# Prologue reordering: squared weights moved to the scalar engine, block 1's input transposes delayed, and tensor-engine weight waits moved to first use

A Trainium2 kernel in raw Bass, reviewed for correctness before it was run.

## The reference

~~~python
import numpy as np
import jax
import jax.numpy as jnp
def _softmax(x, axis=-1):
    return jax.nn.softmax(x, axis=axis)
def _gelu(x):
    return jax.nn.gelu(x, approximate=True)
def _silu(x):
    return jax.nn.silu(x)
def _sigmoid(x):
    return jax.nn.sigmoid(x)
def _layernorm(x, axis=-1, eps=1e-05):
    m = jnp.mean(x, axis=axis, keepdims=True)
    v = jnp.var(x, axis=axis, keepdims=True)
    return (x - m) / jnp.sqrt(v + eps)
def _scatter_add(tgt, idx, src, axis=0):
    return tgt.at[idx].add(src)
def _segment_sum(src, seg, n):
    return jax.ops.segment_sum(src, seg, n)
kernel_name = 'mk_cond_resid_d2_seqx_r2_fda650'
def setup_inputs(seed: int=0):
    np.random.seed(seed)
    _w = jnp.asarray
    def _rec_inputs():
        import jax
        import jax.numpy as jnp
        _rk = jax.random.key(seed)
        x = -0.000125 + 0.9999 * jax.random.normal(jax.random.fold_in(_rk, 1), (32, 512, 512), jnp.float32)
        _lenS = 512 - jax.random.randint(jax.random.fold_in(_rk, 7), (32,), 0, max(1, 512 // 4) + 1, jnp.int32)
        _lenS2 = 512 - jax.random.randint(jax.random.fold_in(_rk, 8), (32,), 0, max(1, 512 // 4) + 1, jnp.int32)
        cond_1024 = 0.00513981 + 1.0024 * jax.random.normal(jax.random.fold_in(_rk, 11), (32, 512), jnp.float32)
        return (x, cond_1024)
    x, cond_1024 = _rec_inputs()
    def _L0_cond_setup():
        import jax, jax.numpy as jnp
        import numpy as np
        IN_FEATURES = 512
        OUT_FEATURES = 512
        BATCH = 32
        SEQ = 512
        EPS = 1e-08
        key = jax.random.key(seed)
        k1, k2, k3 = jax.random.split(key, 3)
        Efou = jax.random.normal(k1, (BATCH, SEQ, IN_FEATURES), dtype=jnp.float32)
        y = jax.random.normal(k2, (BATCH, IN_FEATURES), dtype=jnp.float32)
        weight = jax.random.normal(k3, (IN_FEATURES, OUT_FEATURES), dtype=jnp.float32)
        return {'Efou': Efou, 'y': y, 'weight': weight}
    _L0_cond_all = _L0_cond_setup()
    _L0_cond_in = {k: v for k, v in _L0_cond_all.items() if k in ('weight',)}
    del _L0_cond_all
    def _L1_cond_setup():
        import jax, jax.numpy as jnp
        import numpy as np
        N, T, D, H = (64, 256, 512, 512)
        key = jax.random.key(seed)
        k1, k2, k3, k4 = jax.random.split(key, 4)
        x = jax.random.normal(k1, (N, T, D), dtype=jnp.float32)
        h0 = jax.random.normal(k2, (N, H), dtype=jnp.float32)
        Wx = jax.random.normal(k3, (D, H), dtype=jnp.float32) / jnp.sqrt(jnp.float32(D))
        Wh = jax.random.normal(k4, (H, H), dtype=jnp.float32) / jnp.sqrt(jnp.float32(H))
        b = jnp.zeros((H,), dtype=jnp.float32)
        return {'x': x, 'h0': h0, 'Wx': Wx, 'Wh': Wh, 'b': b}
    _L1_cond_all = _L1_cond_setup()
    _L1_cond_in = {k: v for k, v in _L1_cond_all.items() if k in ('Wx', 'Wh', 'b')}
    del _L1_cond_all
    return {'x': x, 'cond_1024': cond_1024, 'L0_cond_weight': _L0_cond_in['weight'], 'L1_cond_Wx': _L1_cond_in['Wx'], 'L1_cond_Wh': _L1_cond_in['Wh'], 'L1_cond_b': _L1_cond_in['b']}
def reference(x, cond_1024, L0_cond_weight, L1_cond_Wx, L1_cond_Wh, L1_cond_b):
    import jax
    import jax.numpy as jnp
    def _L0_cond_ref(Efou, y, weight):
        import jax, jax.numpy as jnp
        import numpy as np
        IN_FEATURES = 512
        OUT_FEATURES = 512
        BATCH = 32
        SEQ = 512
        EPS = 1e-08
        scale = 1.0 / np.sqrt(np.float32(weight.shape[0]))
        ys = y * scale
        d = jax.lax.rsqrt(jnp.einsum('bi,io->bo', ys * ys, weight * weight) + EPS)
        out = jnp.einsum('bsi,io->bso', Efou * ys[:, None, :], weight) * d[:, None, :]
        return out
    def _L1_cond_ref(x, h0, Wx, Wh, b):
        import jax, jax.numpy as jnp
        import numpy as np
        N, T, D, H = (64, 256, 512, 512)
        xw = jnp.einsum('ntd,dh->nth', x, Wx) + b
        def step(prev_h, xw_t):
            next_h = jnp.tanh(xw_t + prev_h @ Wh)
            return (next_h, next_h)
        _, hs = jax.lax.scan(step, h0, jnp.swapaxes(xw, 0, 1))
        return jnp.swapaxes(hs, 0, 1)
    x = x + _L0_cond_ref(x, cond_1024, L0_cond_weight)
    x = x + _L1_cond_ref(x, cond_1024, L1_cond_Wx, L1_cond_Wh, L1_cond_b)
    return x
_drawn_inputs = setup_inputs
def setup_inputs(seed=0):
    import zlib
    import numpy as np
    out = dict(_drawn_inputs(seed))
    spreads = {'L1_cond_b': (0.0, 0.1)}
    factors = {}
    for name, (base, spread) in spreads.items():
        noise = np.random.default_rng([zlib.crc32(name.encode()), seed]).standard_normal(out[name].shape)
        drawn = base * np.exp(spread * noise) if base else spread * noise
        out[name] = jnp.asarray(drawn.astype(out[name].dtype))
    for name, factor in factors.items():
        out[name] = (out[name] * factor).astype(out[name].dtype)
    return out
~~~

## The kernel before

This version passed the check below.

~~~python
from contextlib import ExitStack
import concourse.bass as bass
from concourse import mybir
F32 = mybir.dt.float32
F32R = mybir.dt.float32r
ALU = mybir.AluOpType
ACT = mybir.ActivationFunctionType
G = 32
NJ = 4
NC = 4
STEPS = 16
QT = 4
NQ = STEPS // QT
DMA = 16
EPS = 1e-8
def build(nc, x, cond, w0, wx, wh, bias, out):
    B, SEQ, D = x.shape
    assert B == G and D == NJ * 128 and SEQ % (2 * STEPS) == 0
    NB = SEQ // STEPS
    COLS = STEPS * B
    HALF = B * QT
    SCALE = 1.0 / float(D) ** 0.5
    x_rows = x.rearrange("b t (j c) -> j b t c", j=NJ)
    out_rows = out.rearrange("b t (j c) -> j b t c", j=NJ)
    cond_rows = cond.rearrange("b (j c) -> j b c", j=NJ)
    def weight_rows(w):
        return w.rearrange("(j k p) n -> j p k n", j=NJ, k=NC)
    with ExitStack() as ctx:
        def sb(name, shape, dt=F32):
            return ctx.enter_context(nc.sbuf_tensor(name, shape, dt))
        def bank(name):
            return ctx.enter_context(nc.psum_tensor(name, [128, 512], F32))
        def sem(name):
            return ctx.enter_context(nc.semaphore(name))
        w0_hi = sb("w0_hi", [128, NC, NC, 128], F32R)
        w0_lo = sb("w0_lo", [128, NC, NC, 128], F32R)
        wx_hi = sb("wx_hi", [128, NC, NC, 128], F32R)
        wx_lo = sb("wx_lo", [128, NC, NC, 128], F32R)
        wh_sb = sb("wh_sb", [128, NC, D])
        cond_r = sb("cond_r", [128, 128])
        ys = sb("ys", [128, NC, B])
        ys2 = sb("ys2", [128, NC, B])
        dem = sb("dem", [128, NC, B])
        dem_s = sb("dem_s", [128, 128])
        dem_0 = sb("dem_0", [128, 128])
        dem_q = sb("dem_q", [128, 128])
        table_probe = sb("table_probe", [128, 2])
        bias_r = sb("bias_r", [128, 128])
        bias_t = sb("bias_t", [128, NC, G])
        x_in = sb("x_in", [128, 2, STEPS, 128])
        x_t = sb("x_t", [128, 2, NC, STEPS, B])
        xs = sb("xs", [128, 2, STEPS, B])
        xs_hi = sb("xs_hi", [128, NC, COLS], F32R)
        xs_lo = sb("xs_lo", [128, NC, COLS], F32R)
        yd = sb("yd", [128, 2, STEPS, B])
        x1_t = sb("x1_t", [128, 2, NC, STEPS, B])
        x1_hi = sb("x1_hi", [128, NC, COLS], F32R)
        x1_lo = sb("x1_lo", [128, NC, COLS], F32R)
        xwb_t = sb("xwb_t", [128, 2, COLS])
        xwb = sb("xwb", [128, 2, STEPS, 128])
        h_r = sb("h_r", [128, 2, 128])
        h_t = sb("h_t", [128, STEPS, NC, B])
        o_t = sb("o_t", [128, 2, QT * 128])
        o_r = sb("o_r", [128, NQ, QT, 128])
        w0_raw = x1_t[:, 1].rearrange("p k t b -> p k (t b)")
        wx_raw = xwb[:, 0].rearrange("p (k t) c -> p k (t c)", k=NC)
        w0_sq = xwb[:, 1].rearrange("p (k t) c -> p k (t c)", k=NC)
        z = [bank(f"z{i}") for i in range(2)]
        y_ps = [bank(f"y_ps{i}") for i in range(2)]
        xw_ps = [bank(f"xw_ps{i}") for i in range(4)]
        cond_in = sem("cond_in")
        bias_in = sem("bias_in")
        w0_in = sem("w0_in")
        wx_in = sem("wx_in")
        wh_in = sem("wh_in")
        bias_clear = sem("bias_clear")
        probe_clear = sem("probe_clear")
        probe_rooted = sem("probe_rooted")
        cond_turned = sem("cond_turned")
        ys_done = sem("ys_done")
        dem_step = sem("dem_step")
        w0_squared = sem("w0_squared")
        dem_summed = sem("dem_summed")
        dem_root = sem("dem_root")
        w0_hi_done = sem("w0_hi_done")
        w0_lo_done = sem("w0_lo_done")
        wx_hi_done = sem("wx_hi_done")
        wx_lo_done = sem("wx_lo_done")
        bias_done = sem("bias_done")
        x_loaded = [sem(f"x_loaded{i}") for i in range(2)]
        x_turned = sem("x_turned")
        xs_scaled = sem("xs_scaled")
        xs_hi_done = sem("xs_hi_done")
        xs_lo_done = sem("xs_lo_done")
        y_done = sem("y_done")
        yd_done = sem("yd_done")
        x1_done = sem("x1_done")
        x1_hi_done = sem("x1_hi_done")
        x1_lo_done = sem("x1_lo_done")
        xw_done = sem("xw_done")
        xwb_done = sem("xwb_done")
        xwb_turned = sem("xwb_turned")
        z_product = sem("z_product")
        z_summed = sem("z_summed")
        h_done = sem("h_done")
        h_turned = sem("h_turned")
        o_summed = sem("o_summed")
        o_turned = sem("o_turned")
        o_stored = [sem(f"o_stored{q}") for q in range(NQ)]
        def blk(n, k=0):
            return (n[0], n[1] + k)
        def par(n):
            return n[1] % 2
        def upto(rate, n, c):
            return 2 * rate * n[0] + (rate * n[1] + c)
        def pairs(n):
            return n[0] + n[1] // 2
        def exists(n):
            return not isinstance(n[0], int) or 0 <= 2 * n[0] + n[1] < NB
        def is_block_0(n):
            return isinstance(n[0], int) and 2 * n[0] + n[1] == 0
        def y_bank(m, c):
            return xw_ps[c] if is_block_0(m) and c >= 2 else y_ps[c % 2]
        def is_early(m, what):
            return is_block_0(m) and what in (scale_x, xs_low, sum_x1, x1_low) or \
                is_block_0(blk(m, -1)) and what in (scale_x, xs_low)
        def wait(eng, semaphore, count):
            if not isinstance(count, int) or count > 0:
                eng.wait_ge(semaphore, count)
        def schedule(eng, window, first=-2, tail=2):
            for n in range(first, 2):
                window((0, n))
            with eng.Fori(1, (NB - tail) // 2) as i:
                for k in range(2):
                    window((i, k))
            for n in range(NB - tail, NB):
                window((0, n))
        def scale_x(eng, m, c):
            if c == 0:
                eng.wait_ge(x_turned, upto(NQ, m, NQ))
            wait(eng, xs_lo_done, upto(NC, m, c - 1))
            eng.tensor_tensor(xs[:, c % 2], x_t[:, par(m), c],
                              ys[:, c:c + 1, :].broadcast_to([128, STEPS, B]), ALU.mult).then_inc(xs_scaled, 1)
        def xs_low(eng, m, c):
            eng.wait_ge(xs_hi_done, upto(NC, m, c + 1))
            eng.tensor_tensor(xs_lo[:, c], xs[:, c % 2].rearrange("p t b -> p (t b)"),
                              xs_hi[:, c].bitcast(F32), ALU.subtract).then_inc(xs_lo_done, 1)
        def sum_x1(eng, m, c):
            eng.wait_ge(yd_done, upto(NC, m, c + 1))
            if c == 0:
                wait(eng, o_summed, upto(NQ, m, -NQ))
            eng.tensor_tensor(x1_t[:, par(m), c], yd[:, c % 2], x_t[:, par(m), c],
                              ALU.add).then_inc(x1_done, 1)
        def x1_low(eng, m, c):
            eng.wait_ge(x1_hi_done, upto(NC, m, c + 1))
            eng.tensor_tensor(x1_lo[:, c], x1_t[:, par(m), c].rearrange("p t b -> p (t b)"),
                              x1_hi[:, c].bitcast(F32), ALU.subtract).then_inc(x1_lo_done, 1)
        def weight_low(eng, k, raw, hi, lo, hi_done, lo_done):
            eng.wait_ge(hi_done, k + 1)
            eng.tensor_tensor(lo[:, k].rearrange("p c (j i) -> p c j i", j=NJ),
                              raw[:, k].rearrange("p (j c i) -> p c j i", j=NJ, c=NC),
                              hi[:, k].bitcast(F32).rearrange("p c (j i) -> p c j i", j=NJ),
                              ALU.subtract).then_inc(lo_done, 1)
        block = ctx.enter_context(nc.Block())
        @block.sync
        def _(sp):
            def load(m):
                if not exists(m):
                    return
                wait(sp, x_turned, upto(NQ, m, -NQ))
                start = 2 * STEPS * m[0] + STEPS * m[1]
                for j in range(NJ):
                    sp.dma_start(x_in[G * j:G * j + G, par(m)],
                                 x_rows[j][:, bass.ds(start, STEPS), :]).then_inc(x_loaded[par(m)], DMA)
            def store(m, q):
                if not exists(m):
                    return
                wait(sp, o_turned, upto(NQ, m, q + 1))
                start = 2 * STEPS * m[0] + (STEPS * m[1] + QT * q)
                for j in range(NJ):
                    sp.dma_start(out_rows[j][:, bass.ds(start, QT), :],
                                 o_r[G * j:G * j + G, q]).then_inc(o_stored[q], DMA)
            for j in range(NJ):
                sp.dma_start(cond_r[G * j:G * j + G, :], cond_rows[j]).then_inc(cond_in, DMA)
            load((0, 0))
            sp.wait_ge(x_loaded[0], NJ * DMA)
            for j in range(NJ):
                sp.dma_start(wx_raw[G * j:G * j + G], weight_rows(wx)[j]).then_inc(wx_in, DMA)
            sp.wait_ge(bias_clear, 1)
            sp.dma_start(bias_r[0:128:G, :], bias.rearrange("(j c) -> j c", j=NJ)).then_inc(bias_in, DMA)
            def window(n):
                load(blk(n, 3))
                if is_block_0(blk(n, 2)):
                    for j in range(NJ):
                        sp.dma_start(wh_sb[G * j:G * j + G], weight_rows(wh)[j]).then_inc(wh_in, DMA)
                store(blk(n, -1), NQ - 1)
                for q in range(NQ - 1):
                    store(n, q)
            schedule(sp, window, tail=4)
            store((0, NB - 1), NQ - 1)
            for q in range(NQ):
                sp.wait_ge(o_stored[q], NJ * DMA * NB)
        @block.scalar
        def _(act):
            act.wait_ge(probe_clear, 1)
            nc.scalar.activation(table_probe[:, 0:1], table_probe[:, 0:1], ACT.Sqrt).then_inc(probe_rooted, 1)
            for j in range(NJ):
                act.dma_start(w0_raw[G * j:G * j + G], weight_rows(w0)[j]).then_inc(w0_in, DMA)
            def split_weight(raw, hi, done):
                for k in range(NC):
                    nc.scalar.activation(hi[:, k].rearrange("p c (j i) -> p c j i", j=NJ),
                                         raw[:, k].rearrange("p (j c i) -> p c j i", j=NJ, c=NC),
                                         ACT.Copy).then_inc(done, 1)
            def tanh(n, t):
                act.wait_ge(z_summed, upto(STEPS, n, t + 1))
                nc.scalar.activation(h_r[:, t % 2], z[t % 2][:, 0:128], ACT.Tanh).then_inc(h_done, 1)
            def xs_high(m, c):
                act.wait_ge(xs_scaled, upto(NC, m, c + 1))
                if c == 0:
                    wait(act, y_done, upto(NC, m, 0))
                nc.scalar.activation(xs_hi[:, c], xs[:, c % 2].rearrange("p t b -> p (t b)"),
                                     ACT.Copy).then_inc(xs_hi_done, 1)
            def x1_high(m, c):
                act.wait_ge(x1_done, upto(NC, m, c + 1))
                if c == 0:
                    wait(act, xw_done, upto(NC, m, 0))
                nc.scalar.activation(x1_hi[:, c], x1_t[:, par(m), c].rearrange("p t b -> p (t b)"),
                                     ACT.Copy).then_inc(x1_hi_done, 1)
            def add_bias(m, c):
                act.wait_ge(xw_done, upto(NC, m, c + 1))
                wait(act, xwb_turned, upto(NC, m, c - 1))
                nc.scalar.activation(xwb_t[:, c % 2], xw_ps[c][:, :], ACT.Identity,
                                     bias=bias_t[:, c, 0:1]).then_inc(xwb_done, 1)
            def window(n):
                ahead, next_ = blk(n, 2), blk(n, 1)
                fills = {1: [(x1_high, next_, 0)], 3: [(x1_high, next_, 1)], 5: [(x1_high, next_, 2)],
                         7: [(x1_high, next_, 3)], 9: [(xs_high, ahead, 0)],
                         10: [(add_bias, next_, 0), (xs_high, ahead, 1)],
                         11: [(add_bias, next_, 1), (xs_high, ahead, 2)],
                         12: [(add_bias, next_, 2), (xs_high, ahead, 3)],
                         14: [(add_bias, next_, 3)]}
                for t in range(STEPS):
                    if exists(n):
                        tanh(n, t)
                    for what, m, c in fills.get(t, []):
                        if exists(m):
                            what(m, c)
            act.wait_ge(w0_in, NJ * DMA)
            split_weight(w0_raw, w0_hi, w0_hi_done)
            for c in range(NC):
                xs_high((0, 0), c)
            act.wait_ge(wx_in, NJ * DMA)
            split_weight(wx_raw, wx_hi, wx_hi_done)
            act.wait_ge(dem_step, 1)
            nc.scalar.activation(dem_0[:, :], dem_s[:, :], ACT.Sqrt).then_inc(dem_root, 1)
            act.wait_ge(probe_rooted, 1)
            nc.scalar.activation(table_probe[:, 1:2], table_probe[:, 0:1], ACT.Tanh)
            act.wait_ge(bias_done, 1)
            schedule(act, window, first=-1)
        @block.gpsimd
        def _(pool):
            def sum_out(pool, m, q):
                pool.wait_ge(h_turned, upto(STEPS, m, QT * q + QT + 1))
                wait(pool, o_turned, upto(NQ, m, q - 1))
                nc.gpsimd.tensor_tensor(
                    o_t[:, q % 2].rearrange("p (t c b) -> p c t b", t=QT, c=NC),
                    h_t[:, QT * q:QT * q + QT].rearrange("p t c b -> p c t b"),
                    x1_t[:, par(m), :, QT * q:QT * q + QT, :], ALU.add).then_inc(o_summed, 1)
            def window(n):
                ahead, next_, last = blk(n, 2), blk(n, 1), blk(n, -1)
                order = [(sum_out, last, 3), (sum_x1, next_, 0), (x1_low, next_, 0), (sum_x1, next_, 1),
                         (x1_low, next_, 1), (sum_out, n, 0), (sum_x1, next_, 2), (x1_low, next_, 2),
                         (sum_x1, next_, 3), (x1_low, next_, 3), (scale_x, ahead, 0), (scale_x, ahead, 1),
                         (sum_out, n, 1), (xs_low, ahead, 0), (scale_x, ahead, 2), (xs_low, ahead, 1),
                         (scale_x, ahead, 3), (xs_low, ahead, 2), (xs_low, ahead, 3), (sum_out, n, 2)]
                for what, m, c in order:
                    if exists(m) and not (is_early(m, what)):
                        what(pool, m, c)
            for k in range(NC):
                weight_low(pool, k, w0_raw, w0_hi, w0_lo, w0_hi_done, w0_lo_done)
            for k in range(NC):
                weight_low(pool, k, wx_raw, wx_hi, wx_lo, wx_hi_done, wx_lo_done)
            pool.wait_ge(ys_done, 1)
            schedule(pool, window, first=-1)
            sum_out(pool, (0, NB - 1), NQ - 1)
        @block.vector
        def _(dve):
            def turn_x(m, q):
                if q == 0:
                    dve.wait_ge(x_loaded[par(m)], 1 * (NJ * DMA * (pairs(m) + 1)))
                    wait(dve, x1_done, upto(NC, m, -NC))
                nc.vector.transpose(
                    x_t[:, par(m), :, QT * q:QT * q + QT, :].rearrange("p c t b -> p t c b"),
                    x_in[:, par(m), QT * q:QT * q + QT, :]).then_inc(x_turned, 1)
            def scale_y(m, c):
                dve.wait_ge(y_done, upto(NC, m, c + 1))
                bank = y_bank(m, c)
                wait(dve, x1_done, upto(NC, m, c - 1))
                nc.vector.tensor_tensor(yd[:, c % 2], bank[:, :].rearrange("p (t b) -> p t b", b=B),
                                        dem[:, c:c + 1, :].broadcast_to([128, STEPS, B]), ALU.mult).then_inc(yd_done, 1)
            def turn_xwb(m, c):
                dve.wait_ge(xwb_done, upto(NC, m, c + 1))
                nc.vector.transpose(xwb[:, par(m), :, G * c:G * c + G],
                                    xwb_t[:, c % 2].rearrange("p (t b) -> p t b", b=B)).then_inc(xwb_turned, 1)
            def turn_out(m, q):
                dve.wait_ge(o_summed, upto(NQ, m, q + 1))
                wait(dve, o_stored[q], upto(NJ * DMA, m, 0))
                nc.vector.transpose(o_r[:, q].rearrange("p t c -> p (t c)"),
                                    o_t[:, q % 2]).then_inc(o_turned, 1)
            def chain(n, t):
                dve.wait_ge(z_product, upto(STEPS, n, t + 1))
                if t == 0:
                    dve.wait_ge(xwb_turned, upto(NC, n, NC))
                nc.vector.tensor_tensor(z[t % 2][:, 0:128], z[t % 2][:, 0:128], xwb[:, par(n), t],
                                        ALU.add).then_inc(z_summed, 1)
                dve.wait_ge(h_done, upto(STEPS, n, t + 1))
                if t % QT == 0:
                    wait(dve, o_summed, upto(NQ, n, t // QT + 1 - NQ))
                nc.vector.transpose(h_t[:, t].rearrange("p c b -> p (c b)"), h_r[:, t % 2]).then_inc(h_turned, 1)
            def window(n):
                ahead, next_, last = blk(n, 2), blk(n, 1), blk(n, -1)
                fills = {0: (scale_y, next_, 0), 2: (scale_y, next_, 1), 4: (scale_y, next_, 2),
                         6: (scale_y, next_, 3), 1: (turn_x, ahead, 0), 3: (turn_x, ahead, 1),
                         5: (turn_x, ahead, 2), 7: (turn_x, ahead, 3), 10: (turn_xwb, next_, 0),
                         11: (turn_xwb, next_, 1), 13: (turn_xwb, next_, 2), 15: (turn_xwb, next_, 3),
                         8: (turn_out, last, 3), 9: (turn_out, n, 0), 12: (turn_out, n, 1),
                         14: (turn_out, n, 2)}
                for t in range(STEPS):
                    if exists(n):
                        chain(n, t)
                    what, m, c = fills[t]
                    if exists(m):
                        what(m, c)
            nc.vector.memset(bias_r[:, :], 0.0).then_inc(bias_clear, 1)
            nc.vector.memset(table_probe[:, :], 0.0).then_inc(probe_clear, 1)
            dve.wait_ge(cond_in, NJ * DMA)
            h_start = h_t[:, STEPS - 1].rearrange("p c b -> p (c b)")
            nc.vector.transpose(h_start, cond_r[:, :]).then_inc(h_turned, 1)
            dve.wait_ge(h_turned, 1)
            ys_flat = ys[:, :, :].rearrange("p c b -> p (c b)")
            nc.vector.tensor_scalar(ys_flat, h_start, SCALE, None, ALU.mult).then_inc(ys_done, 1)
            dve.wait_ge(ys_done, 1)
            nc.vector.tensor_tensor(ys2[:, :, :], ys[:, :, :], ys[:, :, :], ALU.mult).then_inc(ys_done, 1)
            first, second = (0, 0), (0, 1)
            for q in range(NQ):
                turn_x(first, q)
            scale_x(dve, first, 0)
            scale_x(dve, first, 1)
            for c in range(NC):
                xs_low(dve, first, c)
                if c + 2 < NC:
                    scale_x(dve, first, c + 2)
            dve.wait_ge(w0_in, NJ * DMA)
            for k in range(NC):
                nc.vector.tensor_tensor(w0_sq[:, k], w0_raw[:, k], w0_raw[:, k], ALU.mult).then_inc(w0_squared, 1)
            for q in range(NQ):
                turn_x(second, q)
            dve.wait_ge(bias_in, DMA)
            nc.vector.transpose(bias_t[:, :, :].rearrange("p c b -> p (c b)"), bias_r[:, :]).then_inc(bias_done, 1)
            dve.wait_ge(dem_summed, 1)
            nc.vector.tensor_scalar(dem_s[:, :], xw_ps[0][:, 0:128], EPS, None, ALU.add).then_inc(dem_step, 1)
            dve.wait_ge(dem_root, 1)
            nc.vector.reciprocal(dem_0[:, :], dem_0[:, :]).then_inc(dem_step, 1)
            dve.wait_ge(dem_step, 2)
            nc.vector.tensor_tensor(dem_q[:, :], dem_0[:, :], dem_0[:, :], ALU.mult).then_inc(dem_step, 1)
            dve.wait_ge(dem_step, 3)
            nc.vector.tensor_tensor(dem_q[:, :], dem_q[:, :], dem_s[:, :], ALU.mult).then_inc(dem_step, 1)
            dve.wait_ge(dem_step, 4)
            nc.vector.tensor_scalar(dem_q[:, :], dem_q[:, :], -0.5, 1.5, ALU.mult, ALU.add).then_inc(dem_step, 1)
            dve.wait_ge(dem_step, 5)
            nc.vector.tensor_tensor(dem_q[:, :], dem_0[:, :], dem_q[:, :], ALU.mult).then_inc(dem_step, 1)
            dve.wait_ge(dem_step, 6)
            nc.vector.transpose(dem[:, :, :].rearrange("p c b -> p (c b)"), dem_q[:, :]).then_inc(dem_step, 1)
            dve.wait_ge(dem_step, 7)
            scale_y(first, 0)
            sum_x1(dve, first, 0)
            for c in range(NC):
                if c + 1 < NC:
                    scale_y(first, c + 1)
                    sum_x1(dve, first, c + 1)
                x1_low(dve, first, c)
            scale_x(dve, second, 0)
            scale_x(dve, second, 1)
            for c in range(NC):
                xs_low(dve, second, c)
                if c + 2 < NC:
                    scale_x(dve, second, c + 2)
                turn_xwb(first, c)
            schedule(dve, window, first=0)
            turn_out((0, NB - 1), NQ - 1)
        @block.tensor
        def _(pe):
            def passes(ps, w_hi, w_lo, a_hi, a_lo, c, k):
                yield ps[:, :], w_lo[:, k, c], a_hi[:, k], k == 0, False
                yield ps[:, :], w_hi[:, k, c], a_lo[:, k], False, False
                yield ps[:, :], w_hi[:, k, c], a_hi[:, k], False, k == NC - 1
            def y_chunk(m, c):
                if y_bank(m, c) is y_ps[c % 2]:
                    wait(pe, yd_done, upto(NC, m, c - 1))
                for k in range(NC):
                    if c == 0:
                        pe.wait_ge(xs_lo_done, upto(NC, m, k + 1))
                        if is_block_0(m):
                            pe.wait_ge(w0_lo_done, k + 1)
                    for ps, w, a, first, last in passes(y_bank(m, c), w0_hi, w0_lo, xs_hi, xs_lo, c, k):
                        mm = nc.tensor.matmul(ps, w, a, start=first, stop=last)
                        if last:
                            mm.then_inc(y_done, 1)
                        yield
            def xw_chunks(m, parts):
                for c, k in parts:
                    if c == 0:
                        pe.wait_ge(x1_lo_done, upto(NC, m, k + 1))
                    if k == 0:
                        wait(pe, xwb_done, upto(NC, m, c - 3))
                        if is_block_0(m) and c >= 2:
                            pe.wait_ge(yd_done, c + 1)
                    for ps, w, a, first, last in passes(xw_ps[c], wx_hi, wx_lo, x1_hi, x1_lo, c, k):
                        mm = nc.tensor.matmul(ps, w, a, start=first, stop=last)
                        if last:
                            mm.then_inc(xw_done, 1)
                        yield
            def chain(n, t):
                pe.wait_ge(h_turned, upto(STEPS, n, t + 1))
                for k in range(NC):
                    for j in range(NJ):
                        mm = nc.tensor.matmul(z[t % 2][G * j:G * j + G, 0:128], h_t[:, (t - 1) % STEPS, k],
                                              wh_sb[:, k, 128 * j:128 * j + 128], start=(k == 0), stop=(k == NC - 1))
                mm.then_inc(z_product, 1)
            XW_PARTS = [(0, 0), (0, 1), (1, 0), (1, 1), (0, 2), (1, 2), (0, 3), (1, 3)] + \
                       [(c, k) for c in (2, 3) for k in range(NC)]
            PER_STEP = 2 * 3 * NC * NC // STEPS
            WARM = 4
            def keep_warm(count):
                for _ in range(count):
                    nc.tensor.matmul(y_ps[0][:, :], w0_hi[:, 0, 0], xs_hi[:, 0], start=True, stop=True)
            def fill(n):
                ahead, next_ = blk(n, 2), blk(n, 1)
                if exists(next_):
                    for c in range(1, NC):
                        yield from y_chunk(next_, c)
                    yield from xw_chunks(next_, XW_PARTS)
                if exists(ahead):
                    yield from y_chunk(ahead, 0)
            def window(n):
                products = fill(n)
                for t in range(STEPS):
                    if exists(n):
                        chain(n, t)
                    filled = 0
                    while filled < PER_STEP and next(products, True) is None:
                        filled += 1
                    if filled < WARM and exists(n) and t < STEPS - 1:
                        keep_warm(WARM - filled)
                for _ in products:
                    pass
            for _ in y_chunk((0, 0), 0):
                pass
            pe.wait_ge(ys_done, 2)
            pe.wait_ge(w0_squared, NC)
            for k in range(NC):
                for j in range(NJ):
                    mm = nc.tensor.matmul(xw_ps[0][G * j:G * j + G, 0:128], ys2[:, k],
                                          w0_sq[:, k, 128 * j:128 * j + 128], start=(k == 0), stop=(k == NC - 1))
            mm.then_inc(dem_summed, 1)
            pe.wait_ge(wx_lo_done, NC)
            pe.wait_ge(wh_in, NJ * DMA)
            schedule(pe, window, first=-1)
_INS = ['x', 'cond_1024', 'L0_cond_weight', 'L1_cond_Wx', 'L1_cond_Wh', 'L1_cond_b']
_OUTS = [((32, 512, 512), 'float32')]
def kernel(**inputs):
    import numpy as _np
    import concourse.bacc as _bacc
    from concourse import mybir as _mybir
    from concourse.bass_utils import run_bass_kernel_spmd as _run
    nc = _bacc.Bacc("TRN2", target_bir_lowering=False, num_devices=1)
    arrays, args = {}, []
    for name in _INS:
        a = _np.ascontiguousarray(inputs[name])
        arrays[f"in_{name}_dram"] = a
        args.append(nc.dram_tensor(f"in_{name}_dram", a.shape, _mybir.dt.from_np(a.dtype), kind="ExternalInput").ap())
    for i, (shape, dtype) in enumerate(_OUTS):
        dt = _mybir.dt.from_np(_np.dtype(dtype))
        args.append(nc.dram_tensor(f"out_{i}_dram", shape, dt, kind="ExternalOutput").ap())
    build(nc, *args)
    r = _run(nc, [arrays], core_ids=[0])
    return r.results[0]["out_0_dram"]
~~~

## The change

The change shortens the path from launch to the first recurrence step. The x load is issued before the condition load, and the scalar engine squares `w0` right after splitting it, so the vector engine can go straight to the demodulation factor. Block 1's input transposes move into the gaps of block 0's `scale_y`/`sum_x1`/`x1_low` sequence. The tensor engine forms the demodulation sum before the first y chunk, and waits for `wx` and `wh` only where each is first read.

~~~diff
--- before.py
+++ after.py
@@ -179,11 +179,11 @@
                 start = 2 * STEPS * m[0] + (STEPS * m[1] + QT * q)
                 for j in range(NJ):
                     sp.dma_start(out_rows[j][:, bass.ds(start, QT), :],
                                  o_r[G * j:G * j + G, q]).then_inc(o_stored[q], DMA)
+            load((0, 0))
             for j in range(NJ):
                 sp.dma_start(cond_r[G * j:G * j + G, :], cond_rows[j]).then_inc(cond_in, DMA)
-            load((0, 0))
             sp.wait_ge(x_loaded[0], NJ * DMA)
             for j in range(NJ):
                 sp.dma_start(wx_raw[G * j:G * j + G], weight_rows(wx)[j]).then_inc(wx_in, DMA)
             sp.wait_ge(bias_clear, 1)
@@ -246,8 +246,10 @@
                         if exists(m):
                             what(m, c)
             act.wait_ge(w0_in, NJ * DMA)
             split_weight(w0_raw, w0_hi, w0_hi_done)
+            for k in range(NC):
+                nc.scalar.activation(w0_sq[:, k], w0_raw[:, k], ACT.Square).then_inc(w0_squared, 1)
             for c in range(NC):
                 xs_high((0, 0), c)
             act.wait_ge(wx_in, NJ * DMA)
             split_weight(wx_raw, wx_hi, wx_hi_done)
@@ -349,13 +351,8 @@
             for c in range(NC):
                 xs_low(dve, first, c)
                 if c + 2 < NC:
                     scale_x(dve, first, c + 2)
-            dve.wait_ge(w0_in, NJ * DMA)
-            for k in range(NC):
-                nc.vector.tensor_tensor(w0_sq[:, k], w0_raw[:, k], w0_raw[:, k], ALU.mult).then_inc(w0_squared, 1)
-            for q in range(NQ):
-                turn_x(second, q)
             dve.wait_ge(bias_in, DMA)
             nc.vector.transpose(bias_t[:, :, :].rearrange("p c b -> p (c b)"), bias_r[:, :]).then_inc(bias_done, 1)
             dve.wait_ge(dem_summed, 1)
             nc.vector.tensor_scalar(dem_s[:, :], xw_ps[0][:, 0:128], EPS, None, ALU.add).then_inc(dem_step, 1)
@@ -373,13 +370,16 @@
             nc.vector.transpose(dem[:, :, :].rearrange("p c b -> p (c b)"), dem_q[:, :]).then_inc(dem_step, 1)
             dve.wait_ge(dem_step, 7)
             scale_y(first, 0)
             sum_x1(dve, first, 0)
+            turn_x(second, 0)
             for c in range(NC):
                 if c + 1 < NC:
                     scale_y(first, c + 1)
                     sum_x1(dve, first, c + 1)
                 x1_low(dve, first, c)
+                if c + 1 < NQ:
+                    turn_x(second, c + 1)
             scale_x(dve, second, 0)
             scale_x(dve, second, 1)
             for c in range(NC):
                 xs_low(dve, second, c)
@@ -410,8 +410,10 @@
             def xw_chunks(m, parts):
                 for c, k in parts:
                     if c == 0:
                         pe.wait_ge(x1_lo_done, upto(NC, m, k + 1))
+                        if is_block_0(m):
+                            pe.wait_ge(wx_lo_done, k + 1)
                     if k == 0:
                         wait(pe, xwb_done, upto(NC, m, c - 3))
                         if is_block_0(m) and c >= 2:
                             pe.wait_ge(yd_done, c + 1)
@@ -421,8 +423,10 @@
                             mm.then_inc(xw_done, 1)
                         yield
             def chain(n, t):
                 pe.wait_ge(h_turned, upto(STEPS, n, t + 1))
+                if is_block_0(n) and t == 0:
+                    pe.wait_ge(wh_in, NJ * DMA)
                 for k in range(NC):
                     for j in range(NJ):
                         mm = nc.tensor.matmul(z[t % 2][G * j:G * j + G, 0:128], h_t[:, (t - 1) % STEPS, k],
                                               wh_sb[:, k, 128 * j:128 * j + 128], start=(k == 0), stop=(k == NC - 1))
@@ -453,19 +457,17 @@
                     if filled < WARM and exists(n) and t < STEPS - 1:
                         keep_warm(WARM - filled)
                 for _ in products:
                     pass
-            for _ in y_chunk((0, 0), 0):
-                pass
             pe.wait_ge(ys_done, 2)
             pe.wait_ge(w0_squared, NC)
             for k in range(NC):
                 for j in range(NJ):
                     mm = nc.tensor.matmul(xw_ps[0][G * j:G * j + G, 0:128], ys2[:, k],
                                           w0_sq[:, k, 128 * j:128 * j + 128], start=(k == 0), stop=(k == NC - 1))
             mm.then_inc(dem_summed, 1)
-            pe.wait_ge(wx_lo_done, NC)
-            pe.wait_ge(wh_in, NJ * DMA)
+            for _ in y_chunk((0, 0), 0):
+                pass
             schedule(pe, window, first=-1)
 _INS = ['x', 'cond_1024', 'L0_cond_weight', 'L1_cond_Wx', 'L1_cond_Wh', 'L1_cond_b']
 _OUTS = [((32, 512, 512), 'float32')]
 def kernel(**inputs):
~~~

## The check

The check is the build for the chip, then a run in the instruction-level simulator with its race detector on. The run must end, and the outputs must be finite and agree with the reference within bounds. The ways it can end:

A. it passes
B. a data race: two accesses to the same memory (SBUF, PSUM or DRAM) that nothing orders, a PSUM bank conflict among them
C. a semaphore race: a wait that different increments can meet, or an increment or clear that is not ordered with a wait and can change what the wait sees
D. deadlock or hang: instructions wait on each other for ever, whether the build finds the cycle, the simulator stops, or the run times out
E. NaN or inf turns up in an output or on the way
F. wrong values: finite, but they differ from the reference by more than the check allows
G. a read of memory that was never written or still holds another tile's data, or an access out of bounds
H. the build refuses the kernel: no space, an operand or instruction that the hardware rules do not allow, or a check of the builder such as low-precision accumulation
I. the chip stops the program with an error

## The review, before the run

Only the prologue changes. The steady windows and the `Fori` body keep their counts, so the risk lies in the edges that the removed waits used to supply.

**`w0_sq` (aliases `xwb[:, 1]`).** ACT now writes it, after `act.wait_ge(w0_in, NJ * DMA)`. Four activations each increment `w0_squared`, and PE waits for `NC` = 4. The next writer is DVE's `turn_xwb` for block 1, in window 0. DVE has by then passed `dve.wait_ge(dem_summed, 1)`, which follows the PE reads. Both views are [128, 512] fp32 per k, so shapes agree.

**`w0_raw` (aliases `x1_t[:, 1]`).** ACT's split, ACT's Square and Pool's `weight_low` read it. Its next writer is Pool's `sum_x1` for block 1, which waits for `yd_done` >= 5. The chain is Square, `w0_squared`, PE, `dem_summed`, DVE, `yd_done`, Pool, so the new reader is covered. DVE loses its `w0_in` wait, but in this stretch it only touches `x1_t[:, 0]`.

**`wx_hi`/`wx_lo` and `wx_raw` (aliases `xwb[:, 0]`).** The wait became `wx_lo_done >= k + 1` at c == 0 of block 0. In `XW_PARTS`, (1, k) always follows (0, k), and c = 2, 3 follow (0, 3), so every read is covered. `turn_xwb(first, 0)` overwrites `wx_raw` after `xwb_done` 1. That needs `xw_done` 1, which needs `wx_lo_done` 4, so all raw reads are over.

**`wh_sb`.** `chain` is the only reader. The wait sits at n = (0, 0), t = 0, before its first matmul, and PE runs in order afterwards.

**`xw_ps[0]` and `y_ps[0]`.** The demodulation matmuls now precede `y_chunk((0, 0), 0)`. They use different banks, so DVE may read `xw_ps[0]` while PE fills `y_ps[0]`. The xw product reuses `xw_ps[0]` only after `x1_lo_done` 1, which DVE issues after `dem_s` is read. `keep_warm` is unaffected: a full window has 36 + 48 + 12 = 96 products, 6 per step.

**`x_t[:, 1]` and `x_in[:, 1]`.** Block 1's turns are q = 0 once, then c + 1 = 1, 2, 3, so four in all and `x_turned` reaches 8. `scale_x(dve, second, 0)` waits for 8. The reload `load((0, 3))` also waits for 8. `turn_x(second, 0)` waits for `x_loaded[1]` >= 64, and that load has no wait on `x_turned`. `load((0, 2))` still waits for `x_turned` 4, so `x_loaded[0]` cannot pass 64 before its waiters are served.

**Deadlock, the least trusted place.** DVE now reaches `turn_x(second, 3)` only after `y_done` 4 and `x1_hi_done` 3.
- SP issues x0, cond, wx, bias, x1 and wh before any wait on `x_turned`. It blocks for 8 only at `load((0, 3))`, and nothing before that point needs block 3.
- PE needs `ys_done` 2 and `w0_squared` 4, then `xs_lo_done` and `w0_lo_done`. ACT finishes the squares before `xs_high`, with no DVE wait in front of them.
- ACT's `xs_high` for block 0 alternates with DVE's `xs_low`/`scale_x` as before. ACT then waits for `dem_step` 1, which needs the demodulation matmuls and what DVE waits for before them, `bias_in` included.
- DVE's `scale_y(first, 1..3)` needs y chunks 1 to 3. PE runs these in window -1 before it waits for `x1_lo_done`.
- ACT's `x1_high` for block 0 comes before its block 1 `xs_high`, so `x1_low` proceeds. No cycle remains.

**`xs_hi`/`xs_lo` reuse.** Block 1's `xs_high` waits for `y_done` 4. `xs_low` follows it through `xs_hi_done` 5. The first y chunk moving later does not matter.

**Numerics and build.** Square in fp32 replaces a multiply by itself. Square is one of ScalarE's ordinary functions with a budget of 1 ULP, according to the Trainium skill's ScalarE page on activation LUTs. Its default bias takes the same route as the existing Sqrt and Tanh calls. No buffer grows.

Chances: A 93%, B 2%, C 1%, D 1%, E 0.5%, F 1%, G 0.5%, H 0.7%, I 0.3%.

Forecast: A

## The result

The version passed the check.

## Which parts matter

Each of these was run through the same check:

- the change without its part at lines 250 to 357 (from `for c in range(NC):`) of the kernel before: failed with a data race ("RaceCondition: Single-core race (core 0) / READ(x_in) without proper synchronization with prior op WRITE(x_in) that updates x_loaded1 to 80, but this READ only waited on x_loaded1 >= 64. The prior op is SDMA packets on HWDGE queue of SP (qSPDynamicHW) engines 0,1,2,3,4,5,6,7,8,9,10,11,12,13,14,15 (#25 on engine 0). / Prior Instruction I-81 :  SP DMACopy wait:S[x_turned]>=8 out=[dt.float32@x_in_set+2048:[[4096, 32], [128, 16], [1, 128]]] in=[dt.float32@in_x_dram_set+24576:[[262144, 32], [512, 16], [1, 128]]] queue=qSPDynamicHW mode=Copy oob_is_err=True cc")
- the change without its part at lines 382 to 414 (from `scale_x(dve, second, 0)`) of the kernel before: failed with a data race ("RaceCondition: Single-core race (core 0) / READ(wx_lo) without proper synchronization with prior op WRITE(wx_lo) which is Pool instruction #10, but this READ is only synchronized with Pool instructions through #9. / Prior Instruction I-985 :  PL TensorTensor wait:S[wx_hi_done]>=1 out=[dt.float32r@wx_lo_set:[[2048, 128], [1, 512]]] in=[dt.float32@xwb_set:[[4096, 128], [32, 4], [128, 4], [1, 32]], dt.float32@wx_hi_set:[[2048, 128], [1, 512]]] op=AluOpType.subtract  update:S[wx_lo_done]++1")
- the change without its part at lines 457 to 467 (from `for _ in y_chunk((0, 0), 0):`) of the kernel before: passed the check

## Why

The change swaps broad early waits and early work for narrower late ones. It is safe because each removed ordering edge reappears before the first access that needs it.

**Block 1's input turns.** `x_in[:, 1]` is refilled by `load((0, 3))`, which waits for `x_turned` >= 8. Block 0 gives four increments. Block 1 gives `turn_x(second, 0)` once and `turn_x(second, c + 1)` for c = 0, 1, 2, so the count reaches 8 only with block 1's last read.

The first run with a part left out shows what a surplus turn does. It kept the four early turns on the vector engine as well as the new late ones, and also the vector engine's squares in place of the scalar engine's. The early set already took `x_turned` to 8, so the sync engine started block 3's load while the late set still had to read the slot. The message matches. The prior op waits on `S[x_turned]>=8`, writes `x_in_set+2048`, and reads from offset 24576 = 48 * 512, which is step 48, the start of block 3. The late read waited for 64 while this load moves `x_loaded1` to 80.

**`wx_lo` before the first input product.** The tensor engine no longer waits for all of `wx` before the schedule. The replacement is `pe.wait_ge(wx_lo_done, k + 1)`, at c == 0 of block 0. In `XW_PARTS` every (1, k) follows (0, k), and c = 2 and 3 come after (0, 3), so waiting at c == 0 covers all four chunks.

The second run left this wait out and failed with a read of `wx_lo` not ordered behind the Pool subtraction that waits on `S[wx_hi_done]>=1`, which is k = 0. That run also lacked three of the late turns. Their absence should leave `scale_x(dve, second, 0)` short of `x_turned` 8, but the race was reported and no hang was seen.

**Squared weights.** The scalar engine's four `ACT.Square` calls follow `act.wait_ge(w0_in, NJ * DMA)`, and the tensor engine waits for `w0_squared` = `NC`. They come before `act.wait_ge(dem_step, 1)` in scalar order, and that position matters. Placed after it, the scalar engine would wait for the vector engine, the vector engine for `dem_summed`, the tensor engine for `w0_squared`, and that for the scalar engine. That slip was not run.

The new reader of `w0_raw` is also covered. Pool's first overwrite of `x1_t[:, 1]` waits for `yd_done` >= 5, which the vector engine gives only after `dem_summed`, and that follows the squares.

**Tensor order in the prologue.** Restoring the old order, with its two blanket waits, passed. Putting the demodulation sum before `y_chunk((0, 0), 0)` is therefore not needed for correctness. The sum uses `xw_ps[0]` and the chunk uses `y_ps[0]`, so either order is free of conflict.

**Not settled.** The `wh_in` wait in `chain` was not left out by itself, and neither were the Square calls, `turn_x(second, 0)` or the earlier x load. For `wh_in` the argument is the code alone: `chain` is the only reader of `wh_sb`, and the wait stands before its first matmul. No run shows whether the change saves time.

## On a chip

The simulator pass leaves open the prologue's real timing and the exact results of Square and Sqrt on silicon. The Trainium skill's page on ScalarE activation LUTs lists 1 ULP for square and 65536 for sqrt as generation targets, and the code refines the reciprocal root with the `-0.5, 1.5` step; no chip run is shown.

## The review in hindsight

The forecast was right. Two steps decided it, and both match the runs with a part left out. The review counted the turns, "q = 0 once, then c + 1 = 1, 2, 3, so four in all and `x_turned` reaches 8", and tied that 8 to the reload `load((0, 3))`; the first run broke exactly there. It also walked `XW_PARTS` to show that a wait only at c == 0 covers every chunk, and the second run raced on `wx_lo` once that wait was gone.

Its remark that the first y chunk moving later "does not matter" agrees with the third run, though that remark concerned `xs_hi`/`xs_lo` only.

Two small slips are in the deadlock section. It says the sync engine issues its first loads "before any wait on `x_turned`", but does not list the two waits the engine does have there, `sp.wait_ge(x_loaded[0], NJ * DMA)` and `sp.wait_ge(bias_clear, 1)`. Both are harmless: the first needs only the load issued before it, and the second only the vector engine's first memset. It also says that the squares have "no DVE wait in front of them", but the scalar engine opens with `act.wait_ge(probe_clear, 1)`; that is harmless too, since it needs only the vector engine's second memset.

## What to carry to other kernels

When work moves to a later place, check that the old place is gone, and count its semaphore increments over both places. A surplus increment can release a buffer's refill while a later read is still to come, as the doubled turns did here. When a blanket wait is replaced by waits at first use, walk the actual order of uses and confirm that each operand's first read sits behind a count that covers it; the run without the `wx_lo_done` wait raced on the first slice.
